# A change to a kernel

A Trainium2 kernel in raw Bass. Each change is traced through the code before it is run; then its result is given, and at the end why.

## The inputs

The reference program's inputs, by name, type and shape:

~~~text
x: float32 [6250, 64]
src: int32 [200000]
dst: int32 [200000]
edge_attr_8: float32 [200000, 8]
edge_attr_9: float32 [200000, 9]
L0_gnn_W_in: float32 [64, 64]
L0_gnn_b_in: float32 [64]
L0_gnn_W_l: float32 [3, 64, 128]
L0_gnn_b_l: float32 [3, 64]
L0_gnn_gamma_l: float32 [3, 64]
L0_gnn_beta_l: float32 [3, 64]
L1_gnn_W1: float32 [81, 128]
L1_gnn_b1: float32 [128]
L1_gnn_W2: float32 [128, 128]
L1_gnn_b2: float32 [128]
L1_gnn_W3: float32 [128, 64]
L1_gnn_b3: float32 [64]
L1_gnn_U1: float32 [128, 128]
L1_gnn_ub1: float32 [128]
L1_gnn_ln1_g: float32 [128]
L1_gnn_ln1_b: float32 [128]
L1_gnn_U2: float32 [128, 64]
L1_gnn_ub2: float32 [64]
L1_gnn_ln2_g: float32 [64]
L1_gnn_ln2_b: float32 [64]
L1_gnn_G: float32 [128, 64]
L1_gnn_gb: float32 [64]
~~~

## The kernel

This version passes the check below. Parts that the changes do not touch are left out, as marked.

~~~python
from contextlib import ExitStack
import concourse.bass as bass
from concourse import mybir
F32 = mybir.dt.float32
BF16 = mybir.dt.bfloat16
FP16 = mybir.dt.float16
I32 = mybir.dt.int32
U32 = mybir.dt.uint32
ALU = mybir.AluOpType
ACT = mybir.ActivationFunctionType
AX = mybir.AxisListType
P = 128
N_NODES, D, HID = 6250, 64, 128
N_EDGES, N_ATTR, LAYERS = 200000, 17, 3
J = -(-N_NODES // P)
NPAD = P * J
GT = 7
NG = J // GT
TB = 4
BE = TB * P
SLOTS = 4
BODY = SLOTS * BE
NB = -(-N_EDGES // BODY)
EPAD = NB * BODY
ET = EPAD // P
WD = 8
NW = NPAD // WD
WB = P // WD
WT = 3
# ... lines 30 to 32 left out
WG = 7
WQ = NW // WG
WCOLS = WD * J
WSLOTS = 4
QUAD = WSLOTS * WT
DVE_HOTS = QUAD - 1
QUADS = WB // WSLOTS
# ... lines 40 to 45 stand in the diff
LN_EPS = 1e-5
SUM_EPS = 1e-30
BIG = 1e30
DMA = 16
# ... lines 50 to 63 left out
def build(nc, x_in, dst_in, prev_in, first_in, src_in, srcl_in, attr_in, w_in, v_in, out):
    with ExitStack() as ctx:
        def sb(name, shape, dt=F32):
            return ctx.enter_context(nc.sbuf_tensor(name, shape, dt))
        def sem(name):
            return ctx.enter_context(nc.semaphore(name))
# ... lines 70 to 84 left out
        src_all = sb("src_all", [P, ET + SLOTS * TB], I32)
        xres = sb("xres", [P, J, D])
        hbuf = sb("hbuf", [P, J, D])
        ybuf = sb("ybuf", [P, J, D])
        wide = sb("wide", [P, J, P])
        ends = sb("ends", [P, J, P])
        mean, var, rstd, end_tile, end_f, start_f, has, degree = (sb(n, [P, J]) for n in (
            "mean", "var", "rstd", "end_tile", "end_f", "start_f", "has", "degree"))
        end_idx = sb("end_idx", [P, J], I32)
        stage = sb("stage", [P, 2, GT, P])
        stageT = sb("stageT", [P, 2, GT * P])
        idx = sb("idx", [P, SLOTS, TB], I32)
        win_no, win_base = sb("win_no", [P, WG], I32), sb("win_base", [P, WG])
        win_last, win_tile, win_edge = (sb(n, [P, 2 * WG]) for n in ("win_last", "win_tile", "win_edge"))
        win_int = sb("win_int", [P, 2 * WG], I32)
# ... lines 100 to 107 left out
        shift_c = sb("shift_c", [P, D])
        use_counts = sb("use_counts", [P, 1], I32)
        arena = sb("arena", [P, 20400])
        def carve(at, n, parts=P):
# ... lines 112 to 122 left out
        firsts = carve(8208, ET).bitcast(I32)
# ... lines 124 to 126 left out
        win_rows, win_end_rows = (carve(at, WG * P, WQ).bitcast(I32).rearrange("p (c e) -> p c e", c=WG)
# ... lines 128 to 130 left out
        BLK = J * P
# ... lines 132 to 140 left out
        squares = stage[:, :, :, :].rearrange("p s t f -> p (s t f)")[:, 0:WCOLS // 2].bitcast(BF16)
        first_parts = carve(2 * BLK // 2, J * PARTS * D // 2).bitcast(BF16).rearrange("p (a c) -> p a c", a=J)
        parts = carve(at, J * PARTS * D // 2).bitcast(BF16).rearrange("p (a c) -> p a c", a=J)
# ... lines 144 to 152 left out
        dst_tiles = dst_in.rearrange("o (t e) -> (o t) e", e=P)
# ... lines 154 to 156 left out
        setup = sem("setup")
        masks_ready, masks_stored = sem("masks_ready"), sem("masks_stored")
        tile_known, tile_fetched = sem("tile_known"), sem("tile_fetched")
        end_known, start_summed, ends_known = (sem(n) for n in ("end_known", "start_summed", "ends_known"))
        pack_ready, pack_stored = sem("pack_ready"), sem("pack_stored")
# ... lines 162 to 168 stand in the diff
        gran_known, gran_fetched = sem("gran_known"), sem("gran_fetched")
        ext_ready, ext_turned, diag_ready, ext_spread, way_known = (sem(n) for n in (
            "ext_ready", "ext_turned", "diag_ready", "ext_spread", "way_known"))
        keys_ready, keys_turned, keys_copied = sem("keys_ready"), sem("keys_turned"), sem("keys_copied")
        hot_ready, win_counted, block_part, block_free, bank_free = (sem(n) for n in (
            "hot_ready", "win_counted", "block_part", "block_free", "bank_free"))
# ... lines 175 to 182 stand in the diff
        attr_loaded = [sem(f"attr_loaded{k}") for k in range(SLOTS)]
        class PassSems:
            def __init__(self, tag):
                self.idx_ready = sem(tag + "idx_ready")
# ... lines 187 to 212 left out
        node_staged, node_turned, node_copied, node_product, node_used = (sem(n) for n in (
            "node_staged", "node_turned", "node_copied", "node_product", "node_used"))
# ... lines 215 to 221 stand in the diff
        alone = {e: sem("alone_" + e) for e in ("sp", "act", "pe", "pool", "dve")}
        block = ctx.enter_context(nc.Block())
        LOADS = 5
        @block.sync
        def _(sp):
            sp.sem_inc(e0.out_free, 1)
            sp.sem_inc(e1.out_free, 1)
            for t, d in ((dst_l, dst_in), (src_l, srcl_in)):
                sp.dma_start(t, d.rearrange("o (p e) -> (o p) e", p=P)).then_inc(edges_loaded, DMA)
            sp.dma_start(firsts, first_in.partition_broadcast(P)).then_inc(edges_loaded, DMA)
            sp.dma_start(prev_l, prev_in.rearrange("o (p e) -> (o p) e", p=P)).then_inc(loaded, DMA)
            sp.dma_start(xres[:, :, :], x_in).then_inc(loaded, DMA)
            sp.dma_start(weights[:, :], w_in).then_inc(loaded, DMA)
            sp.dma_start(rowvec[:, :], v_in.partition_broadcast(P)).then_inc(loaded, DMA)
            sp.dma_start(src_all[:, :], src_in).then_inc(loaded, DMA)
# ... lines 237 to 239 left out
            sp.dma_start(edge_w, bass.AP(edge_d.tensor, 0, [[GE, EROWS], [1, P]])).then_inc(rows_stored, DMA)
            sp.wait_ge(masks_ready, 2)
            for m, t in ((drop_d, drop_l), (keep_d, keep_l)):
                sp.dma_start(m[:, 0:EPAD].rearrange("o (p e) -> (o p) e", p=P), t).then_inc(masks_stored, DMA)
                sp.dma_start(m[:, EPAD:EPAD + ET], t[0:1, :]).then_inc(masks_stored, DMA)
                sp.dma_start(m[:, EPAD + ET:EPAD + BODY], t[1:2, 0:BODY - ET]).then_inc(masks_stored, DMA)
            sp.wait_ge(masks_stored, 6 * DMA)
            def store_h():
                sp.dma_start(h_tab.rearrange("(j p) d -> p j d", p=P), hbuf[:, :, :])\
                  .then_inc(h_stored, DMA)
            def store_rows(e, c, i):
# ... lines 251 to 256 left out
                sp.sem_inc(e.out_free, 1)
# ... lines 258 to 276 left out
            def by_counts():
                def store_block(j, r, n):
# ... lines 279 to 282 left out
                    sp.sem_inc(block_free, 1)
# ... lines 284 to 287 left out
                def load_block(l, j, r):
                    sp.wait_ge(block_used, l * J + j + 1)
# ... lines 290 to 292 left out
                with sp.Fori(0, LAYERS - 1) as m:
                    l = m + 1
                    sp.wait_ge(block_used, l * J + RING)
                    sp.sem_inc(alone["sp"], 1)
# ... lines 297 to 306 left out
            sp.wait_ge(x_ready, 1)
# ... lines 308 to 314 left out
            with sp.Fori(0, NB) as i:
# ... lines 316 to 319 left out
                for k in range(SLOTS):
                    sp.wait_ge(e1.scan_done, SLOTS * i + k + 1 + SLOTS)
                    sp.dma_start(segmask[:, k, :],
                                 keep_d[:, bass.ds((i + 1) * BODY + k * BE, BE)].partition_broadcast(P))\
# ... lines 324 to 329 left out
            sp.dma_start(out, xres[:, :, :]).then_inc(y_stored, DMA)
            sp.wait_ge(y_stored, DMA)
        @block.gpsimd
        def _(pool):
# ... lines 334 to 337 left out
            pool.iota(win_no[:, :], [[WQ, WG]], base=0, channel_multiplier=1).then_inc(ids_ready, 1)
# ... lines 339 to 345 left out
            pool.wait_ge(win_tile_known, 1)
            for c in range(WG):
# ... lines 348 to 358 stand in the diff
                for n in range(WT):
                    to = g * WE + n * P
# ... lines 361 to 366 stand in the diff
                                        bass.IndirectOffsetOnAxis(ap=end_idx[:, j:j + 1].bitcast(U32), axis=0))\
                    .then_inc(tile_fetched, DMA)
            pool.wait_ge(gran_fetched, WG * WT * DMA)
            pool.wait_ge(tile_fetched, J * DMA)
            def gather(e, c, i, table, width):
                for k in range(SLOTS):
                    pool.wait_ge(e.xt_done, SLOTS * c + k + 1)
                    pool.tensor_copy(idx[:, k, :], src_all[:, bass.ds(i * (SLOTS * TB) + k * TB, TB)])\
                        .then_inc(e.idx_ready, 1)
                    pool.wait_ge(e.idx_ready, SLOTS * c + k + 1)
                    pool.sem_inc(alone["pool"], 1)
                    for t in range(TB):
                        pool.indirect_dma_start(rows[:, k, t, 0:width], None, table,
                                                bass.IndirectOffsetOnAxis(ap=idx[:, k, t:t + 1].bitcast(U32), axis=0))\
                            .then_inc(e.gathered[k], DMA)
            def fetch_ends(e):
                for j in range(J):
                    pool.indirect_dma_start(ends[:, j, :], None, scan_rows,
                                            bass.IndirectOffsetOnAxis(ap=end_idx[:, j:j + 1].bitcast(U32), axis=0))\
# ... lines 386 to 389 left out
            with pool.If_eq(counts, 0):
                pool.wait_ge(ends_known, 1)
                with pool.Fori(0, LAYERS) as l:
                    pool.wait_ge(h_stored, DMA * (l + 1))
                    pool.sem_inc(alone["pool"], 1)
# ... lines 395 to 397 left out
                    pool.sem_inc(alone["pool"], 1)
# ... lines 399 to 401 left out
            with pool.Fori(0, NB) as i:
                for k in range(SLOTS):
                    pool.wait_ge(e1.idx_ready, SLOTS * i + k + 1)
                    pool.sem_inc(alone["pool"], 1)
# ... lines 406 to 413 left out
            gain, bias = (V(n).unsqueeze(1).to_broadcast([P, J, D]) for n in ("ln2_g", "ln2_b"))
            pool.tensor_tensor(hbuf[:, :, :], ybuf[:, :, :], bias, ALU.mult).then_inc(gate_scaled, 1)
            pool.wait_ge(gate_scaled, 1)
            pool.tensor_tensor(ybuf[:, :, :], ybuf[:, :, :], gain, ALU.mult).then_inc(gate_scaled, 1)
            pool.tensor_tensor(hbuf[:, :, :], hbuf[:, :, :], xres[:, :, :], ALU.add).then_inc(gate_scaled, 1)
        @block.tensor
        def _(pe):
            def turn(n, s, width):
                pe.wait_ge(node_staged, n + 1)
                pe.wait_ge(node_copied, n + 1)
                pe.sem_inc(alone["pe"], 1)
# ... lines 425 to 439 left out
            def node_phase(n0, width, products, slots=2):
                turn(n0, 0, width)
                with pe.Fori(0, NG // 2) as i:
                    for s in range(2):
                        turn(n0 + 2 * i + s + 1, 1 - s, width)
                        multiply(n0 + 2 * i + s, s, width, products, slots)
                multiply(n0 + NG - 1, 0, width, products, slots)
            pe.sem_inc(node_product, 2)
            pe.sem_inc(e0.xt_done, SLOTS)
            pe.sem_inc(e0.back_done, SLOTS)
            pe.sem_inc(e1.xt_done, SLOTS)
            pe.sem_inc(e1.back_done, SLOTS)
# ... lines 452 to 466 left out
            def by_edges():
                node_starts()
                pe.wait_ge(starts_read, 1)
                with pe.Fori(0, LAYERS) as l:
                    with pe.Fori(0, NB) as i:
                        c = l * NB + i
                        b = c * SLOTS
                        for k in range(SLOTS):
                            pe.wait_ge(e0.gathered[k], TB * DMA * (c + 1))
# ... lines 476 to 480 left out
                        for k in range(SLOTS):
                            pe.wait_ge(e0.top_done, b + k + 1)
                            pe.sem_inc(alone["pe"], 1)
                            pe.matmul(xT[k][0:D, :], neg_ident[:, :], top[:, k * BE + 1:(k + 1) * BE + 1],
                                      start=False, stop=True, skip_group_check=True).then_inc(e0.shift_done, 1)
                        for k in range(SLOTS):
                            pe.wait_ge(e0.scan_done, b + k + 1 + SLOTS)
                            pe.wait_ge(e0.out_ready, b + k + 1)
                            pe.sem_inc(alone["pe"], 1)
# ... lines 490 to 495 left out
            def by_counts():
# ... lines 497 to 504 left out
                def block_sums(j, r, rhs, a0=0, a1=J):
                    for a in range(a0, a1):
                        last = pe.matmul(ps[:, r % 2, 0:PARTS * D], blocks[:, r, a, :], rhs[:, a, :],
                                         start=(a == 0), stop=(a == J - 1), skip_group_check=True)
                    if a1 == J:
                        last.then_inc(block_used, 1)
# ... lines 511 to 523 left out
                def first_sums_ready(j):
                    pe.wait_ge(block_part, (WB // 2) * (j + 1))
                    pe.wait_ge(sums_read, j + 1)
                def later_sums(l, j, r, n):
                    pe.wait_ge(sums_read, l * J + j + 1)
                    pe.wait_ge(block_loaded[r], DMA * n)
                    block_sums(j, r, parts)
                pe.sem_inc(block_used, RING)
# ... lines 532 to 538 stand in the diff
                        for q in range(QUADS):
                            count_windows(j + 1, q)
                            if q == 0:
                                first_sums_ready(j)
                            if q < QUADS - 1:
                                block_sums(j, r, first_parts, q * J // (QUADS - 1), (q + 1) * J // (QUADS - 1))
                first_sums_ready(J - 1)
                block_sums(J - 1, 0, first_parts)
                node_starts()
# ... lines 548 to 554 stand in the diff
                            later_sums(l, RING * i + r, r, (BODIES + (r == 0)) * m + i + 1)
                    later_sums(l, J - 1, 0, (BODIES + 1) * (m + 1))
                    layer_product(l)
# ... lines 558 to 563 left out
            node_phase(G_TABLE, D, [(W("W1x"), HID)])
            with pe.Fori(0, NB) as i:
                b = i * SLOTS
                for k in range(SLOTS):
# ... lines 568 to 570 left out
                    pe.wait_ge(e1.gathered[k], TB * DMA * (i + 1))
                    for t in range(TB):
                        last = pe.matmul(xT[k][:, t * P:(t + 1) * P], rows[:, k, t, :], ident[:, :],
                                         start=False, stop=(t == TB - 1), skip_group_check=True)
# ... lines 575 to 589 left out
        def _(act):
            def copy_turned(n, s, width, **func):
                act.wait_ge(node_turned, n + 1)
                act.wait_ge(node_product, n + 1)
                act.activation(stageT[0:width, s, :], ps[0:width, 2 * s:2 * s + 2, :].rearrange("p b c -> p (b c)")[:, 0:GT * P],
                               **(func or {"func": ACT.Copy})).then_inc(node_copied, 1)
            def node_phase(n0, width, **func):
                with act.Fori(0, NG // 2) as i:
                    for s in range(2):
                        copy_turned(n0 + 2 * i + s, s, width, **func)
                copy_turned(n0 + NG - 1, 0, width, **func)
            def sqrt(n):
                act.wait_ge(var_ready, n)
                act.activation(rstd[:, :], var[:, :], ACT.Sqrt).then_inc(sd_ready, 1)
            def copy_out(e, c):
                act.wait_ge(e.out_free, c + 1)
                for k in range(SLOTS):
                    act.wait_ge(e.back_done, c * SLOTS + k + 1 + SLOTS)
                    act.activation(outrow[:, k, :, :].rearrange("p t f -> p (t f)"), back[k], ACT.Copy)\
                        .then_inc(e.out_ready, 1)
            act.sem_inc(node_copied, 2)
            act.sem_inc(e0.term_done, SLOTS)
            act.sem_inc(e0.out_ready, SLOTS)
            act.sem_inc(e1.silu2_done, SLOTS)
            act.sem_inc(e1.out_ready, SLOTS)
            act.wait_ge(nodes_ready, 1)
            act.wait_ge(edges_loaded, 3 * DMA)
            junk = ends[:, :, :].rearrange("p j f -> p (j f)")
            def search(j):
                if j >= 4:
# ... lines 620 to 626 stand in the diff
            node_phase(G_IN, D, func=ACT.Relu)
            for j in range(BEFORE, J):
                search(j)
            def layer_product(l):
                act.wait_ge(floored, l + 1)
                act.activation(ends[:, :, D:P], ends[:, :, D:P], ACT.Ln).then_inc(ln_done, 1)
                node_phase(l * NG + G_LAYER, 2 * D)
                sqrt(NORM_L + l)
            def by_edges():
                with act.Fori(0, LAYERS) as l:
                    with act.Fori(0, NB) as i:
                        c = l * NB + i
                        b = c * SLOTS
                        for k in range(SLOTS):
                            act.wait_ge(e0.fall_done, b + k + 1)
                            act.activation(bufA[0:D, k, :], bufA[0:D, k, :], ACT.Exp).then_inc(e0.decay_done, 1)
                            act.wait_ge(e0.shift_done, b + k + 1)
                            act.wait_ge(e0.scan_done, b + k + 1)
                            act.activation(bufB[0:D, k, :], xT[k][0:D, :], ACT.Exp).then_inc(e0.term_done, 1)
                        copy_out(e0, c)
                    layer_product(l)
            def by_counts():
                for n, (key, i) in enumerate((key, i) for key in (keyT_a, keyT_b.rearrange("p w i -> p i w")) for i in range(WT)):
                    act.wait_ge(keys_turned, n + 1)
                    for h, (g0, g1) in enumerate(((0, 4), (4, WG))):
                        act.activation(key[:, i, g0 * WQ:g1 * WQ], ps[:, 2 * (n % 2) + h, 0:(g1 - g0) * WQ], ACT.Copy)\
# ... lines 653 to 661 stand in the diff
                    for m in range(WB // 2):
                        two = 4 + 2 * (m % 2)
                        act.wait_ge(win_counted, WB * j + 2 * (m + 1) + WSLOTS)
                        act.activation(blocks[:, r, :, 2 * m * WD:2 * (m + 1) * WD].rearrange("p a (w d) -> p a w d", w=2),
                                       ps[:, two:two + 2, 0:WCOLS].rearrange("p w (d a) -> p a w d", a=J), ACT.Copy)\
                            .then_inc(block_part, 1)
                        act.wait_ge(block_part, (WB // 2) * j + m + 1)
                        act.sem_inc(bank_free, 1)
                        if m % 2 == 1 and not (last and m == WB // 2 - 1):
                            one_hot(QUADS * j + m // 2 + 1)
                def one_hot(n):
                    act.wait_ge(win_counted, WSLOTS * (n + 1))
                    act.activation(squares, iota_w[:, :], ACT.Square, scale=-1.0,
                                   bias=keyT_a[:, WT - 1, bass.ds(WSLOTS * n + WSLOTS - 1, 1)]).then_inc(square_ready, 1)
# ... lines 676 to 682 stand in the diff
                        fill_block(2 * i + r, r)
# ... lines 684 to 690 stand in the diff
            with act.If_ne(counts, 0):
                by_counts()
# ... lines 693 to 699 stand in the diff
                    act.wait_ge(e1.xt_done, b + k + 1 + SLOTS)
                    act.activation(bufA[:, k, :], xT[k], ACT.Silu).then_inc(e1.silu1_done, 1)
                for k in range(SLOTS):
                    act.wait_ge(e1.w2_done, b + k + 1)
                    act.wait_ge(e1.scan_done, b + k + 1)
                    act.activation(bufB[:, k, :], xT[k], ACT.Silu, bias=W("b2")).then_inc(e1.silu2_done, 1)
                copy_out(e1, i)
            node_phase(G_SUM, HID)
            node_phase(G_UPDATE, 2 * D)
            act.wait_ge(gate_in, 1)
            act.activation(ybuf[:, :, :], ybuf[:, :, :], ACT.Sigmoid).then_inc(gate_done, 1)
            sqrt(NORM_U)
            node_phase(G_OUT, HID, func=ACT.Silu, scale=W("ln1_g"), bias=W("ln1_b"))
            sqrt(NORM_O)
        @block.vector
        def _(dve):
            class Chain:
                def __init__(self, s, base=0):
                    self.s, self.base, self.n = s, base, 0
                def __call__(self, ins):
                    self.n += 1
                    ins.then_inc(self.s, 1)
                    dve.wait_ge(self.s, self.base + self.n)
            def per_node(a, n):
                return a.unsqueeze(2).to_broadcast([P, a.shape[1], n])
            def per_feature(a, reps):
                return a.unsqueeze(1).to_broadcast([P, reps, a.shape[1]])
# ... lines 727 to 736 left out
            def inverse_deviation(link, n, v, tmp, width):
                link(dve.tensor_tensor(tmp, v, v, ALU.mult))
                link(dve.tensor_reduce(var[:, :], tmp, AX.X, ALU.add))
                dve.tensor_scalar(var[:, :], var[:, :], 1.0 / width, LN_EPS, ALU.mult, ALU.add).then_inc(var_ready, 1)
                dve.wait_ge(sd_ready, n)
                link(dve.reciprocal(rstd[:, :], rstd[:, :]))
            def scale_by_rstd(link, v, width):
                link(dve.tensor_tensor(v, v, per_node(rstd[:, :], width), ALU.mult))
            def group(buf, g):
                return buf[:, bass.ds(g * GT, GT), :]
            def product(bank, cols):
                return ps[:, bank:bank + 2, :].rearrange("p b c -> p (b c)")[:, 0:GT * cols]\
                    .rearrange("p (t c) -> p t c", c=cols)
            def node_phase(n0, stage_group, use_group):
                def restage(g, s):
                    dve.wait_ge(node_turned, n0 + g - 1)
                    stage_in(g, s)
                def use(g, s):
                    dve.wait_ge(node_product, n0 + g + 3)
                    use_group(g, s).then_inc(node_used, 1)
                def stage_in(g, s):
                    stage_group(g, s).then_inc(node_staged, 1)
                stage_in(0, 0)
                stage_in(1, 1)
                with dve.Fori(0, (NG - 3) // 2) as i:
                    for s in range(2):
                        restage(2 * i + s + 2, s)
                        use(2 * i + s, s)
                restage(NG - 1, 0)
                use(NG - 3, 0)
                use(NG - 2, 1)
                use(NG - 1, 0)
                dve.wait_ge(node_used, n0 + NG + 2)
                dve.sem_inc(alone["dve"], 1)
            dve.sem_inc(node_used, 2)
            link = Chain(setup)
            dve.sem_inc(e0.scan_done, SLOTS)
# ... lines 774 to 779 stand in the diff
            link(dve.tensor_scalar(hi, src_l, 7, None, ALU.logical_shift_right))
            link(dve.scalar_tensor_tensor(pack, dst_l, float(J), hi, ALU.mult, ALU.add))
            link(dve.tensor_scalar(pack, pack, 7, None, ALU.logical_shift_left))
# ... lines 783 to 805 stand in the diff
            search_edges(0, win_rows)
            link(dve.tensor_copy(win_int[0:WQ, 0:WG], win_edge[0:WQ, 0:WG]))
            link(dve.tensor_scalar(win_int[0:WQ, 0:WG], win_int[0:WQ, 0:WG], GE.bit_length() - 1, None, ALU.logical_shift_right))
            link(dve.tensor_copy(rstd[0:WQ, 0:WG], win_int[0:WQ, 0:WG]))
# ... lines 810 to 815 stand in the diff
            dve.tensor_scalar(keep_l, starts, -1.0, 1.0, ALU.mult, ALU.add).then_inc(masks_ready, 1)
            link(dve.tensor_scalar(win_base[:, :], win_base[:, :], float(WCOLS), None, ALU.mult))
            link(dve.tensor_copy(iota_w[:, :], iota_i[:, :]))
            link(dve.tensor_copy(iota_s[:, :, :], iota_i[:, 0:P].unsqueeze(2).to_broadcast([P, P, QUAD])))
            link(dve.scalar_tensor_tensor(bound[:, :], V("gamma"), -1.0, V("gamma"), ALU.mult, ALU.max))
            babs = stage[:, 0, 0:LAYERS, 0:D]
            beta = V("beta").rearrange("p (l d) -> p l d", l=LAYERS)
            by_layer = bound[:, :].rearrange("p (l d) -> p l d", l=LAYERS)
            link(dve.scalar_tensor_tensor(babs, beta, -1.0, beta, ALU.mult, ALU.max))
            link(dve.scalar_tensor_tensor(by_layer, by_layer, NORM_MAX, babs, ALU.mult, ALU.add))
            link(dve.tensor_scalar(bound[:, :], bound[:, :], 0.5, None, ALU.mult))
# ... lines 827 to 829 left out
            in_link = Chain(chain["in"])
            dve.wait_ge(masks_stored, 6 * DMA)
            in_link(dve.tensor_copy(ybuf[:, :, :], xres[:, :, :]))
            subtract_mean(in_link, ybuf[:, :, :], D)
            inverse_deviation(in_link, NORM_IN, ybuf[:, :, :], carve(0, J * D).rearrange("p (j d) -> p j d", j=J), D)
            node_phase(G_IN, lambda g, s: dve.tensor_tensor(stage[:, s, :, 0:D], group(ybuf, g),
                                                            per_node(rstd[:, bass.ds(g * GT, GT)], D), ALU.mult),
                       lambda g, s: dve.tensor_tensor(group(hbuf, g), product(4 + 2 * s, D), per_feature(V("b_in"), GT), ALU.add))
            dve.sem_inc(h_ready, 1)
            dve.wait_ge(win_end_fetched, WG * DMA)
            search_edges(WG, win_end_rows)
            link(dve.tensor_tensor(win_edge[0:WQ, 0:WG], win_edge[0:WQ, WG:2 * WG], win_edge[0:WQ, 0:WG], ALU.subtract))
            link(dve.tensor_reduce(peak[0:WQ, 0:1], win_edge[0:WQ, 0:WG], AX.X, ALU.max))
            link(dve.tensor_scalar(peak[0:WQ, 0:1], peak[0:WQ, 0:1], float(MAX_WINDOW), None, ALU.is_gt))
            link(dve.tensor_tensor(peak[:, 3:4], peak[:, 0:1], peak[:, 1:2], ALU.add))
            def node_ends():
# ... lines 846 to 849 left out
                dve.scalar_tensor_tensor(end_f[:, :], end_tile[:, :], float(P), var[:, :], ALU.mult, ALU.add).then_inc(end_known, 1)
# ... lines 851 to 862 left out
            dve.tensor_scalar(extreme[:, D:2 * D], extreme[:, D:2 * D], -1.0, None, ALU.mult).then_inc(ext_ready, 1)
            dve.wait_ge(ext_turned, 1)
            link(dve.tensor_reduce(rstd[:, 0:1], ps[:, 0, 0:P], AX.X, ALU.max))
            dve.tensor_scalar(diag[:, :], ident[:, :], rstd[:, 0:1], None, ALU.mult).then_inc(diag_ready, 2)
# ... lines 867 to 874 left out
            dve.tensor_copy(use_counts[:, :], rstd[:, 0:1]).then_inc(way_known, 1)
# ... lines 876 to 884 left out
            def layer_tail(l):
                link = Chain(chain["l"], l * LAYER_LINKS)
                bias = rowvec[:, bass.ds(l * D + V_COLS["b_l"][0], D)]
# ... lines 888 to 901 left out
                dve.sem_inc(alone["dve"], 1)
                assert link.n == LAYER_LINKS
            def by_edges():
# ... lines 905 to 907 left out
                with dve.Fori(0, LAYERS) as l:
                    with dve.Fori(0, NB) as i:
                        c = l * NB + i
                        b = c * SLOTS
                        for k in range(SLOTS):
# ... lines 913 to 925 left out
                            dve.tensor_tensor(fall, top[:, lo:hi], top[:, lo + 1:hi + 1], ALU.subtract).then_inc(e0.diff_done, 1)
# ... lines 927 to 929 left out
                        for k in range(SLOTS):
# ... lines 931 to 937 left out
                            dve.tensor_tensor_scan(scan[0:D, lo + 1:hi + 1], bufA[0:D, k, :], bufB[0:D, k, :],
                                                   scan[0:D, lo:lo + 1], ALU.mult, ALU.add).then_inc(e0.scan_done, 1)
                        dve.wait_ge(e0.scan_done, b + SLOTS + SLOTS)
                        dve.tensor_copy(scan[0:D, 0:1], scan[0:D, BODY:BODY + 1]).then_inc(e0.scan_carried, 1)
                    link = Chain(chain["agg"], 2 * l)
                    dve.wait_ge(e0.ends_fetched, (l + 1) * (J * DMA))
                    dve.tensor_scalar(ends[:, :, D:P], ends[:, :, D:P], SUM_EPS, None, ALU.max).then_inc(floored, 1)
                    dve.wait_ge(ln_done, l + 1)
                    link(dve.tensor_tensor(ends[:, :, 0:D], ends[:, :, 0:D], ends[:, :, D:P], ALU.add))
                    link(dve.tensor_tensor(ends[:, :, 0:D], ends[:, :, 0:D], per_node(has[:, :], D), ALU.mult))
                    dve.sem_inc(alone["dve"], 1)
                    layer_tail(l)
                dve.wait_ge(h_stored, DMA * (LAYERS + 1))
            def by_counts():
                dve.wait_ge(gran_fetched, WG * WT * DMA)
                link = Chain(chain["way"], WAY_LINKS)
# ... lines 954 to 956 left out
                by_window = key_a.rearrange("p (g e) -> p g e", g=WG)
                dve.tensor_tensor(by_window, ka.rearrange("p (g e) -> p g e", g=WG),
                                  win_base[0:WQ, :].unsqueeze(2).to_broadcast([WQ, WG, WE]), ALU.subtract)\
# ... lines 960 to 974 stand in the diff
                                      ps[:, r % 2, 0:PARTS * D].rearrange("p (n d) -> p d n", n=PARTS), AX.X, ALU.add)\
                        .then_inc(sums_read, 1)
                def aggregate(l):
                    link = Chain(chain["agg"], 3 * l)
                    dve.wait_ge(sums_read, J * (l + 1) + 2)
                    dve.tensor_scalar(ends[:, :, D:P], ends[:, :, D:P], SUM_EPS, None, ALU.max).then_inc(floored, 1)
                    dve.wait_ge(ln_done, l + 1)
                    link(dve.tensor_tensor(ends[:, :, 0:D], ends[:, :, D:P], per_feature(shift_c[:, :], J), ALU.add))
                    link(dve.tensor_tensor(ends[:, :, 0:D], ends[:, :, 0:D], per_node(has[:, :], D), ALU.mult))
                    link(dve.scalar_tensor_tensor(shift_c[:, :], shift_c[:, :], 0.5, bound[:, bass.ds(l * D, D)], ALU.mult, ALU.add))
                    dve.sem_inc(alone["dve"], 1)
                def source_hots(w, slot):
                    keys = keyT_b[:, bass.ds(w, WSLOTS), :].rearrange("p w i -> p (w i)")
                    dve.tensor_tensor(hot_b[slot], iota_s[:, :, :], keys.unsqueeze(1).to_broadcast([P, P, QUAD]),
                                      ALU.is_equal).then_inc(src_hot_ready, 1)
                def one_hots(j):
                    for q in range(QUADS):
                        for s in range(WSLOTS):
# ... lines 993 to 997 left out
                            for t in range(min(WT, DVE_HOTS - WT * s)):
                                dve.tensor_scalar(hot_a[:, s, t, :], iota_w[:, :], keyT_a[:, t, bass.ds(w, 1)], None, ALU.is_equal)\
# ... lines 1000 to 1002 left out
                make_parts(0, first_parts)
                dve.sem_inc(sums_read, 2)
# ... lines 1005 to 1014 left out
                with dve.Fori(0, LAYERS - 1) as m:
                    l = m + 1
                    make_parts(l, parts)
# ... lines 1018 to 1024 left out
            counts = dve.to_reg(dve.value_load(use_counts[0:1, 0:1], min_val=0, max_val=1))
            with dve.If_ne(counts, 0):
                by_counts()
# ... lines 1028 to 1046 stand in the diff
                    dve.wait_ge(e1.xt_done, b + k + 1 + SLOTS)
                    dve.tensor_copy(idx[:, k, :], src_all[:, bass.ds((i + 1) * (SLOTS * TB) + k * TB, TB)])\
                        .then_inc(e1.idx_ready, 1)
                for k in range(SLOTS):
# ... lines 1051 to 1058 left out
                    dve.tensor_tensor_scan(scan[:, lo + 1:hi + 1], segmask[:, k, :], bufB[:, k, :], scan[:, lo:lo + 1],
                                           ALU.mult, ALU.add).then_inc(e1.scan_done, 1)
                dve.wait_ge(e1.scan_done, b + SLOTS + SLOTS)
                dve.tensor_copy(scan[:, 0:1], scan[:, BODY:BODY + 1]).then_inc(e1.scan_carried, 1)
            link = Chain(chain["s"])
            link(dve.tensor_tensor(ybuf[:, :, :], per_node(degree[:, :], D), per_feature(V("b3"), J), ALU.mult))
            dve.wait_ge(e1.ends_fetched, J * DMA)
            node_phase(G_SUM, lambda g, s: dve.tensor_tensor(stage[:, s, :, :], group(ends, g),
                                                             per_node(has[:, bass.ds(g * GT, GT)], P), ALU.mult),
                       lambda g, s: dve.tensor_tensor(group(ybuf, g), product(4 + 2 * s, D), group(ybuf, g), ALU.add))
            def stage_group(g, s):
                dve.tensor_copy(stage[:, s, :, 0:D], group(hbuf, g))
                return dve.tensor_copy(stage[:, s, :, D:2 * D], group(ybuf, g))
# ... lines 1072 to 1075 left out
            dve.sem_inc(gate_in, 1)
# ... lines 1077 to 1087 left out
            dve.tensor_tensor(xres[:, :, :], upd, hbuf[:, :, :], ALU.add).then_inc(y_ready, 1)
LAYER_LINKS = 7
WAY_LINKS = 10
def kernel(**inputs):
# ... lines 1092 to 1108 left out
    parts = {"w_l": np.concatenate([a[g0 + "W_l"][l].T for l in range(LAYERS)], axis=1), "w_in": a[g0 + "W_in"].T,
# ... lines 1110 to 1127 left out
~~~

## The check

Each version is built for the chip and then run in the instruction-level simulator with its race detector on. The run must end, and the outputs must be finite and agree with the reference within bounds. A version can fail by a data race, a semaphore race, a deadlock, NaN or inf, wrong values, a read of memory that it has not written, or a refusal by the build. The simulator fills memory that was never written with NaN and refuses most reads of bytes that still belong to an earlier tile.

## Change 1, to the kernel above

~~~diff
--- before.py
+++ after.py
@@ -40,6 +40,7 @@
 RING = 4
 BODIES = J // RING
 PARTS = 3
+HALVES = (0, (J + 1) // 2), ((J + 1) // 2, J)
 MAX_WINDOW = WE - GE + 1
 MAX_RANGE = 40.0
 NORM_MAX = 8.0
@@ -162,7 +163,7 @@
         rows_stored = sem("rows_stored")
         edges_loaded = sem("edges_loaded")
         win_tile_known, win_fetched = sem("win_tile_known"), sem("win_fetched")
-        win_end_known, win_end_fetched = sem("win_end_known"), sem("win_end_fetched")
+        win_end_known, win_end_fetched, win_searched = (sem(n) for n in ("win_end_known", "win_end_fetched", "win_searched"))
         gate_scaled = sem("gate_scaled")
         nodes_ready, nodes_searched, degrees_ready = sem("nodes_ready"), sem("nodes_searched"), sem("degrees_ready")
         node_tiles, starts_read = sem("node_tiles"), sem("starts_read")
@@ -175,8 +176,8 @@
         src_hot_ready, act_hot_ready, square_ready = (sem(n) for n in ("src_hot_ready", "act_hot_ready", "square_ready"))
         block_stored = [sem(f"block_stored{r}") for r in range(2)]
         block_loaded = [sem(f"block_loaded{r}") for r in range(RING)]
-        exp_in, exp_done, parts_ready, block_used, sums_read = (sem(n) for n in (
-            "exp_in", "exp_done", "parts_ready", "block_used", "sums_read"))
+        exp_in, exp_done, rest_ready, part_done, parts_ready, block_used, sums_read = (sem(n) for n in (
+            "exp_in", "exp_done", "rest_ready", "part_done", "parts_ready", "block_used", "sums_read"))
         floored, ln_done = sem("floored"), sem("ln_done")
         h_ready, h_stored, p_ready, p_stored = (sem(n) for n in ("h_ready", "h_stored", "p_ready", "p_stored"))
         x_ready, y_ready, y_stored = sem("x_ready"), sem("y_ready"), sem("y_stored")
@@ -215,7 +216,7 @@
         G_IN, G_LAYER = 0, NG
         G_TABLE, G_SUM, G_UPDATE, G_OUT = (NG * (1 + LAYERS + n) for n in range(4))
         e0, e1 = LayerPassSems("l0_"), MessagePassSems("l1_")
-        chain = {t: sem("chain_" + t) for t in ("in", "l", "p", "u", "o", "s", "agg", "exp", "way")}
+        chain = {t: sem("chain_" + t) for t in ("in", "l", "p", "u", "o", "s", "agg", "way")}
         var_ready, sd_ready = sem("var_ready"), sem("sd_ready")
         NORM_IN, NORM_L, NORM_P, NORM_U, NORM_O = 1, 2, 2 + LAYERS, 3 + LAYERS, 4 + LAYERS
         gate_in, gate_done, x_summed = (sem(n) for n in ("gate_in", "gate_done", "x_summed"))
@@ -348,11 +349,6 @@
                 pool.indirect_dma_start(win_rows[:, c, :], None, dst_tiles,
                                         bass.IndirectOffsetOnAxis(ap=win_int[0:WQ, c:c + 1].bitcast(U32), axis=0))\
                     .then_inc(win_fetched, DMA)
-            pool.wait_ge(win_end_known, 1)
-            for c in range(WG):
-                pool.indirect_dma_start(win_end_rows[:, c, :], None, dst_tiles,
-                                        bass.IndirectOffsetOnAxis(ap=win_int[0:WQ, WG + c:WG + c + 1].bitcast(U32), axis=0))\
-                    .then_inc(win_end_fetched, DMA)
             pool.wait_ge(gran_known, 1)
             pool.wait_ge(rows_stored, DMA)
             for g in range(WG):
@@ -361,6 +357,11 @@
                     pool.indirect_dma_start(win_edges[:, to:to + P], None, edge_w,
                                             bass.IndirectOffsetOnAxis(ap=gran[0:WQ, g, n:n + 1].bitcast(U32), axis=0))\
                         .then_inc(gran_fetched, DMA)
+            pool.wait_ge(win_end_known, 1)
+            for c in range(WG):
+                pool.indirect_dma_start(win_end_rows[:, c, :], None, dst_tiles,
+                                        bass.IndirectOffsetOnAxis(ap=win_int[0:WQ, WG + c:WG + c + 1].bitcast(U32), axis=0))\
+                    .then_inc(win_end_fetched, DMA)
             pool.wait_ge(tile_known, 1)
             for j in range(J):
                 pool.indirect_dma_start(wide[:, j, :].bitcast(I32), None, dst_tiles,
@@ -532,7 +533,7 @@
                 pe.sem_inc(win_counted, WSLOTS)
                 for q in range(QUADS):
                     count_windows(0, q)
-                pe.wait_ge(parts_ready, PARTS)
+                pe.wait_ge(parts_ready, 2)
                 with pe.Fori(0, J // 2) as i:
                     for r in range(2):
                         j = 2 * i + r
@@ -548,7 +549,7 @@
                 layer_product(0)
                 with pe.Fori(0, LAYERS - 1) as m:
                     l = m + 1
-                    pe.wait_ge(parts_ready, PARTS * (l + 1))
+                    pe.wait_ge(parts_ready, 2 * (l + 1))
                     pe.sem_inc(alone["pe"], 1)
                     with pe.Fori(0, BODIES) as i:
                         for r in range(RING):
@@ -620,7 +621,13 @@
                     act.wait_ge(nodes_searched, j - 3)
                 act.activation(junk[:, (j % 4) * ET:(j % 4 + 1) * ET], firsts, ACT.Sign, bias=after_node[:, j:j + 1],
                                accum_out=sign_sum[:, j:j + 1]).then_inc(nodes_searched, 1)
-            BEFORE = 36
+            for g in range(WG):
+                act.activation(junk[:, (g % 4) * ET:(g % 4 + 1) * ET], firsts, ACT.Sign, bias=win_last[:, WG + g:WG + g + 1],
+                               accum_out=win_tile[:, WG + g:WG + g + 1]).then_inc(win_searched, 1)
+                if g >= 3:
+                    act.wait_ge(win_searched, g - 2)
+            act.wait_ge(win_searched, WG)
+            BEFORE = 28
             for j in range(BEFORE):
                 search(j)
             sqrt(NORM_IN)
@@ -653,9 +660,14 @@
                             .then_inc(keys_copied, 1)
                 act.sem_inc(block_free, 2)
                 act.sem_inc(bank_free, WSLOTS // 2)
-                def exponential(l):
-                    act.wait_ge(exp_in, l + 1)
-                    act.activation(ybuf[:, :, :], ybuf[:, :, :], ACT.Exp).then_inc(exp_done, 1)
+                def exponential(l, out):
+                    for n, (a, b) in enumerate(HALVES):
+                        act.wait_ge(exp_in, 2 * l + n + 1)
+                        act.activation(ends[:, a:b, 0:D], ybuf[:, a:b, :], ACT.Exp)
+                        act.activation(out[:, a:b, 0:D], ybuf[:, a:b, :], ACT.Exp).then_inc(exp_done, 1)
+                    for n, (a, b) in enumerate(HALVES):
+                        act.wait_ge(rest_ready, 2 * l + n + 1)
+                        act.activation(out[:, a:b, D:2 * D], ybuf[:, a:b, :], ACT.Copy).then_inc(part_done, 1)
                 def fill_block(j, r, last=False):
                     act.wait_ge(block_free, j + 1)
                     act.wait_ge(block_used, j + RING - 1)
@@ -676,7 +688,7 @@
                     act.wait_ge(square_ready, n + 1)
                     act.activation(hot_a[:, WSLOTS - 1, WT - 1, :], squares, ACT.Relu, scale=-1.0, bias=ones[:, 0:1])\
                         .then_inc(act_hot_ready, 1)
-                exponential(0)
+                exponential(0, first_parts)
                 one_hot(0)
                 with act.Fori(0, J // 2) as i:
                     for r in range(2):
@@ -684,7 +696,7 @@
                 fill_block(J - 1, 0, last=True)
                 layer_product(0)
                 with act.Fori(0, LAYERS - 1) as m:
-                    exponential(m + 1)
+                    exponential(m + 1, parts)
                     layer_product(m + 1)
             act.wait_ge(way_known, 1)
             counts = act.to_reg(act.value_load(use_counts[0:1, 0:1], min_val=0, max_val=1))
@@ -693,7 +705,7 @@
             with act.Else():
                 by_edges()
             sqrt(NORM_P)
-            node_phase(G_TABLE, D)
+            node_phase(G_TABLE, D, func=ACT.Relu)
             with act.Fori(0, NB) as i:
                 b = i * SLOTS
                 for k in range(SLOTS):
@@ -774,6 +786,9 @@
             dve.sem_inc(e1.scan_done, SLOTS)
             dve.wait_ge(ids_ready, 4)
             link(dve.tensor_copy(node_no[:, :], end_idx[:, :]))
+            link(dve.tensor_copy(win_base[:, :], win_no[:, :]))
+            link(dve.tensor_scalar(win_last[:, 0:WG], win_base[:, :], float(WD), -1.0, ALU.mult, ALU.add))
+            link(dve.tensor_scalar(win_last[:, WG:2 * WG], win_base[:, :], -float(WD), -(WD - 0.5), ALU.mult, ALU.add))
             dve.tensor_scalar(after_node[:, :], node_no[:, :], -1.0, -0.5, ALU.mult, ALU.add).then_inc(nodes_ready, 1)
             dve.wait_ge(edges_loaded, 3 * DMA)
             hi = starts.bitcast(I32)
@@ -783,23 +798,16 @@
             link(dve.tensor_scalar(hi, src_l, P - 1, None, ALU.bitwise_and))
             dve.tensor_tensor(pack, pack, hi, ALU.bitwise_or).then_inc(pack_ready, 1)
             dve.wait_ge(pack_ready, 1)
-            link(dve.tensor_copy(win_base[:, :], win_no[:, :]))
-            link(dve.tensor_scalar(win_last[:, 0:WG], win_base[:, :], float(WD), -1.0, ALU.mult, ALU.add))
-            link(dve.tensor_scalar(win_last[:, WG:2 * WG], win_base[:, :], float(WD), WD - 1.0, ALU.mult, ALU.add))
             junk = hbuf[:, :, :].rearrange("p j d -> p (j d)")[:, 0:ET]
-            def search_tiles(a):
-                for c in range(a, a + WG):
-                    link(dve.tensor_scalar(junk, firsts, win_last[:, c:c + 1], 0.0, ALU.is_le, ALU.add,
-                                           accum_out=win_tile[:, c:c + 1]))
-                link(dve.tensor_scalar(win_tile[:, a:a + WG], win_tile[:, a:a + WG], -1.0, 0.0, ALU.add, ALU.max))
-                return dve.tensor_copy(win_int[:, a:a + WG], win_tile[:, a:a + WG])
+            for c in range(WG):
+                link(dve.tensor_scalar(junk, firsts, win_last[:, c:c + 1], 0.0, ALU.is_le, ALU.add, accum_out=win_tile[:, c:c + 1]))
+            link(dve.tensor_scalar(win_tile[:, 0:WG], win_tile[:, 0:WG], -1.0, 0.0, ALU.add, ALU.max))
+            dve.tensor_copy(win_int[:, 0:WG], win_tile[:, 0:WG]).then_inc(win_tile_known, 1)
             def search_edges(a, tile_rows):
                 to = win_edge[0:WQ, a:a + WG]
                 link(dve.tensor_tensor(win_upto, tile_rows, win_last[0:WQ, a:a + WG].unsqueeze(2).to_broadcast([WQ, WG, P]), ALU.is_le))
                 link(dve.tensor_reduce(to, win_upto, AX.X, ALU.add))
                 link(dve.scalar_tensor_tensor(to, win_tile[0:WQ, a:a + WG], float(P), to, ALU.mult, ALU.add))
-            search_tiles(0).then_inc(win_tile_known, 1)
-            search_tiles(WG).then_inc(win_end_known, 1)
             link(dve.tensor_copy(step_f[:, :], step_i[:, :]))
             dve.wait_ge(win_tile_known, 1)
             dve.wait_ge(win_fetched, WG * DMA)
@@ -810,6 +818,12 @@
             link(dve.tensor_tensor(gran_f[0:WQ, :, :], rstd[0:WQ, 0:WG].unsqueeze(2).to_broadcast([WQ, WG, WT]),
                                    step_f[0:WQ, :].unsqueeze(1).to_broadcast([WQ, WG, WT]), ALU.add))
             dve.tensor_copy(gran[0:WQ, :, :], gran_f[0:WQ, :, :]).then_inc(gran_known, 1)
+            last_tile = win_tile[:, WG:2 * WG]
+            dve.wait_ge(win_searched, WG)
+            link(dve.tensor_scalar(win_last[:, WG:2 * WG], win_last[:, WG:2 * WG], -1.0, -0.5, ALU.mult, ALU.add))
+            link(dve.tensor_scalar(last_tile, last_tile, -0.5, ET / 2 - 1.0, ALU.mult, ALU.add))
+            link(dve.tensor_scalar(last_tile, last_tile, 0.0, None, ALU.max))
+            dve.tensor_copy(win_int[:, WG:2 * WG], last_tile).then_inc(win_end_known, 1)
             dve.wait_ge(loaded, LOADS * DMA)
             link(dve.tensor_tensor(starts, dst_l, prev_l, ALU.not_equal))
             dve.tensor_scalar(drop_l, starts, -BIG, None, ALU.mult).then_inc(masks_ready, 1)
@@ -960,15 +974,16 @@
                     .then_inc(keys_ready, 1)
                 dve.tensor_copy(key_b, kb).then_inc(keys_ready, 1)
                 def make_parts(l, out):
-                    link = Chain(chain["exp"], 2 * l)
-                    dve.tensor_tensor(ybuf[:, :, :], hbuf[:, :, :], per_feature(shift_c[:, :], J), ALU.subtract).then_inc(exp_in, 1)
-                    dve.wait_ge(exp_done, l + 1)
-                    for n in range(PARTS):
-                        part = out[:, :, n * D:(n + 1) * D]
-                        dve.tensor_copy(part, ybuf[:, :, :]).then_inc(parts_ready, 1)
-                        if n < PARTS - 1:
-                            dve.wait_ge(parts_ready, PARTS * l + n + 1)
-                            link(dve.tensor_tensor(ybuf[:, :, :], ybuf[:, :, :], part, ALU.subtract))
+                    part = [out[:, :, n * D:(n + 1) * D] for n in range(PARTS)]
+                    for a, b in HALVES:
+                        dve.tensor_tensor(ybuf[:, a:b, :], hbuf[:, a:b, :], per_feature(shift_c[:, :], b - a), ALU.subtract)\
+                            .then_inc(exp_in, 1)
+                    for n, (a, b) in enumerate(HALVES):
+                        dve.wait_ge(exp_done, 2 * l + n + 1)
+                        dve.tensor_tensor(ybuf[:, a:b, :], ends[:, a:b, 0:D], part[0][:, a:b, :], ALU.subtract).then_inc(rest_ready, 1)
+                    for n, (a, b) in enumerate(HALVES):
+                        dve.wait_ge(part_done, 2 * l + n + 1)
+                        dve.tensor_tensor(part[2][:, a:b, :], ybuf[:, a:b, :], part[1][:, a:b, :], ALU.subtract).then_inc(parts_ready, 1)
                 def read_sums(l, j, r):
                     dve.wait_ge(block_used, l * J + j + 1 + RING)
                     dve.tensor_reduce(ends[:, bass.ds(j, 1), D:P].rearrange("p o d -> p (o d)"),
@@ -1028,19 +1043,21 @@
             with dve.Else():
                 by_edges()
             link = Chain(chain["p"])
-            dve.tensor_tensor(xres[:, :, :], xres[:, :, :], hbuf[:, :, :], ALU.add).then_inc(x_ready, 1)
+            dve.tensor_tensor(ybuf[:, :, :], xres[:, :, :], hbuf[:, :, :], ALU.add).then_inc(x_ready, 1)
             dve.wait_ge(x_ready, 1)
-            link(dve.tensor_copy(ybuf[:, :, :], xres[:, :, :]))
             subtract_mean(link, ybuf[:, :, :], D)
             inverse_deviation(link, NORM_P, ybuf[:, :, :], wide[:, :, 0:D], D)
-            scale_by_rstd(link, ybuf[:, :, :], D)
             dve.memset(scan[:, 0:1], 0.0).then_inc(e1.scan_carried, 1)
-            link(dve.tensor_scalar(hbuf[:, :, :], ybuf[:, :, :], 0.0, None, ALU.max))
-            node_phase(G_TABLE, lambda g, s: dve.tensor_copy(stage[:, s, :, 0:D], group(hbuf, g)),
+            node_phase(G_TABLE, lambda g, s: dve.tensor_tensor(stage[:, s, :, 0:D], group(ybuf, g),
+                                                               per_node(rstd[:, bass.ds(g * GT, GT)], D), ALU.mult),
                        lambda g, s: dve.tensor_tensor(group(wide, g), product(4 + 2 * s, HID), per_feature(V("b1"), GT), ALU.add))
             dve.sem_inc(p_ready, 1)
+            link(dve.tensor_copy(idx[:, :, :].rearrange("p k t -> p (k t)"), src_all[:, 0:SLOTS * TB]))
+            dve.sem_inc(e1.idx_ready, SLOTS)
+            link(dve.tensor_tensor(xres[:, :, :], xres[:, :, :], hbuf[:, :, :], ALU.add))
+            scale_by_rstd(link, ybuf[:, :, :], D)
+            link(dve.tensor_scalar(hbuf[:, :, :], ybuf[:, :, :], 0.0, None, ALU.max))
             dve.tensor_tensor(xres[:, :, :], xres[:, :, :], hbuf[:, :, :], ALU.add).then_inc(x_summed, 1)
-            dve.tensor_copy(idx[:, :, :].rearrange("p k t -> p (k t)"), src_all[:, 0:SLOTS * TB]).then_inc(e1.idx_ready, SLOTS)
             with dve.Fori(0, NB) as i:
                 b = i * SLOTS
                 for k in range(SLOTS):
~~~

### Trace

1. The diff, in order:
 - Adds `HALVES` = (0,25),(25,49).
 - Adds semaphores `win_searched`, `rest_ready`, `part_done`; drops `chain["exp"]`.
 - Pool: the `win_end_rows` fetch moves behind the `gran` fetches.
 - PE: `parts_ready` targets become 2 and 2*(l+1).
 - ACT: seven Sign searches into `win_tile[:, WG:]`; `BEFORE` 36 to 28.
 - ACT: `exponential(l, out)` writes `ends[:, :, 0:D]` and parts 0 and 1; `node_phase(G_TABLE)` uses Relu.
 - DVE: `win_base`/`win_last` move ahead of `nodes_ready`; the end-tile search leaves DVE and a conversion block follows `gran_known`.
 - DVE: `make_parts` works in halves.
 - DVE tail: `x_ready` goes on a `ybuf` add, stage is scaled by `rstd`, and the `xres`/`hbuf` work and the `idx` copy move after `p_ready`.

2. Is `win_last` written before ACT reads it as bias? DVE runs `wait_ge(ids_ready, 4)`, then three linked instructions, and only then increments `nodes_ready`. ACT has `wait_ge(nodes_ready, 1)` and `edges_loaded, 3 * DMA`. The old `win_base` copy of `win_no` had no other wait on the iotas than `ids_ready, 4`, with every line between printed, so that wait covers the moved copy too.

3. The junk ring on ACT: NB=98, EPAD=200704, ET=1568, and 4*1568=6272=J*P, so four slots fill `ends` exactly. g=0..3 use slots 0..3. After g=3 the wait is 1, so g=4 rewrites slot 0 once search 0 is done. After g=5 the wait is 3, so g=6 rewrites slot 2 after search 2. The wait for 7 precedes `search(0)`. No slot is rewritten early.

4. Values: the bias is -8w-7.5, so Sign is +1 for firsts>8w+7 and otherwise -1, never 0. The sum is 1568-2c, where c counts firsts<=8w+7. `-0.5*sum + ET/2 - 1` = c-1, then max with 0, as the old code had. The restored `win_last` is 8w+7.5-0.5=8w+7, the old WD-1 form. For w=0 that is 7, for w=783 it is 6271. All are exact in fp32.

5. Does DVE rewrite `win_last[:, WG:]` under ACT's reads? `dve.wait_ge(win_searched, WG)` comes first. ACT writes `win_tile` columns 7..13 while DVE accumulates columns 0..6, so the bytes are disjoint. Later readers in `search_edges(WG, ...)` follow linked writes.

6. Can the Pool move make a cycle? Pool waits `gran_known`, `rows_stored`, then `win_end_known`. DVE gives `gran_known` before it waits `win_searched`, and ACT reaches 7 using only step 2's waits. DVE's `win_end_fetched` wait comes after `win_end_known`. No cycle forms. As to bytes, the carve offsets are left out. The old code left both fetch groups in flight together and waited for `win_end_fetched` only just before `search_edges(WG)`, so an alias written between would already have been unordered; the new interval lies inside the old one.

7. `BEFORE`=28: searches 28..48 run after `node_phase`; j=28 waits `nodes_searched` 25. All 49 still run, and DVE's input phase depends only on `sqrt` and `copy_turned`.

8. `make_parts`, l=0: DVE writes `ybuf` 0:25 (`exp_in` 1) and 25:49 (`exp_in` 2). ACT waits 1, writes Exp to `ends`, then Exp to `out` with `exp_done` 1; likewise 2. DVE waits `exp_done` 1, writes the rest into `ybuf` (`rest_ready` 1), then half 2. ACT waits `rest_ready` 1, copies part 1, `part_done` 1. DVE waits `part_done` 1 and writes part 2, `parts_ready` 1; then 2. For l=2 the targets are 5 and 6 throughout, and PE waits 6. Every counter gets exactly two per layer, and neither engine waits on something later in its own stream.

9. The first Exp, into `ends`, has no increment. Is it finished when `exp_done` lets DVE read `ends` and overwrite `ybuf`? Both are on ACT, and "PSUM — Partial Sum Buffer" in the Trainium skill calls the ScalarE queue strict FIFO with engine-attached updates on completion. The second activation writes after the first in that stream, and the unchanged `stage_group` relies on the same shape: a first copy without increment, a second one carrying it. The suspicion closes.

10. Same-engine RAW on DVE: part 2 reads `ybuf` written by the subtraction. The path `rest_ready` → ACT → `part_done` → DVE orders it. PE's reads of parts 0 and 1 are ordered by `part_done` and then `parts_ready`.

11. Does ACT now write `first_parts` (arena 6272..10976) or `parts` too early? `firsts` at 8208..9776 lies under `first_parts`. ACT's own searches are over, and the key transposes have been waited for as `keys_turned` 6 before `exponential(0)`. DVE's readers precede `exp_in`. At layer 1 PE's last `block_used` reaches DVE through the wait in `read_sums`, which precedes `exp_in`. The offset of `parts` is left out, yet all later-layer ring blocks lie elsewhere, since they are live with it.

12. Is `ends[:, :, 0:D]` free? `read_sums` writes only D:P. `aggregate` writes 0:D after `sums_read`, which follows PE's parts wait and hence DVE's reads. The next layer's ACT write waits `exp_in`, after `layer_tail`.

13. Arithmetic: part0=bf16(e), rest=e-part0, part1=bf16(rest), part2=bf16(rest-part1). That is the old split; both Exps take the same input. The bf16 outputs are in SBUF, so no PSUM dtype rule applies.

14. Tail: `ybuf`=xres+h; centred; stage=`ybuf*rstd`; ACT's Relu on the transposed copy gives the old relu(norm). Afterwards xres+=h with the old `hbuf`, `ybuf*=rstd`, `hbuf`=relu, xres+=hbuf. `rstd` is untouched between, since the next `sqrt` waits `var_ready` for NORM_U. Each dependent pair is linked.

15. Does early `idx_ready` expose anything? The `idx` copy is linked before `sem_inc(e1.idx_ready, SLOTS)`, so the Pool values 1..4 mean finished data. The next increment waits `e1.xt_done`, behind those gathers. Gathers may now overlap the `xres`, `hbuf` and `ybuf` work, which are tensors of their own. `p_ready` still follows the finished `wide`. What SP does on `x_ready` is partly left out; the printed SP read of `xres` is the final store.

16. Weighing: the riskiest new access is DVE's read of `ends[:, a:b, 0:D]` from an activation with no increment. It is closed by `.then_inc(exp_done, 1)` on the following ACT instruction. No count, value or order was found broken, so the forecast is a pass, with residual risk in the unprinted carves.

Verdict before the run: it passes the check (chance of passing: 87 in 100).

### Result

The version passed the check.

## Why change 1 passed

A near version failed with a data race:

~~~text
RaceCondition: Single-core race (core 0)
WRITE(win_last) without proper synchronization with prior op READ(win_last) which is Activation instruction #1, but this WRITE is only synchronized with Activation instructions through #0.
Prior Instruction I-3074 : ACT Activation wait:S[edges_loaded]>=48 out=[dt.float32@ends_set:[[6272, 128], [1, 1568]], dt.float32@win_tile_set+7:[[14, 128], [1, 1]]] in=[dt.int32@arena_set+8208:[[20400, 128], [1, 1568]], dt.float32@win_last_set+7:[[14, 128], [1, 1]], 1, 0] func=ActivationFunctionType.Sign  update:S[win_searched]++1
[cut]
~~~

From that version to this one:

~~~diff
--- before.py
+++ after.py
@@ -820,6 +820,6 @@
             dve.tensor_copy(gran[0:WQ, :, :], gran_f[0:WQ, :, :]).then_inc(gran_known, 1)
             last_tile = win_tile[:, WG:2 * WG]
+            dve.wait_ge(win_searched, WG)
             link(dve.tensor_scalar(win_last[:, WG:2 * WG], win_last[:, WG:2 * WG], -1.0, -0.5, ALU.mult, ALU.add))
-            dve.wait_ge(win_searched, WG)
             link(dve.tensor_scalar(last_tile, last_tile, -0.5, ET / 2 - 1.0, ALU.mult, ALU.add))
             link(dve.tensor_scalar(last_tile, last_tile, 0.0, None, ALU.max))
~~~

The easiest place to break is the in-place rewrite of `win_last[:, WG:2 * WG]` on DVE. The change hands the end-tile search to ACT. ACT reads each of these columns as the bias of a Sign search, while DVE later turns the negated values back into 8w+7 in the same bytes. Those two engines share no queue order.

The line that keeps it right is `dve.wait_ge(win_searched, WG)`. Each of the seven searches carries `.then_inc(win_searched, 1)`, so the value 7 means that all bias reads and all `accum_out` writes are done.

The near version differs only in placing that wait after the `win_last` rewrite. Its message names WRITE(win_last) against READ(win_last) by I-3074, a Sign activation with bias at `win_last_set+7` and accumulator at `win_tile_set+7`, which is the search for g=0. In that version the wait still guarded `last_tile`, so only the bias bytes were exposed.

The rule comes from the message and the code: a write must be ordered behind another engine's earlier read of the same bytes. The Trainium skill's architecture overview agrees that engines run in parallel and meet only through semaphores. A late search with a flipped bias would count the wrong tiles; that is not run.

On a chip. No chip run of this version is shown, and a pass in the simulator leaves that open.

The trace in hindsight. Step 5 decided it: it asked whether DVE rewrites `win_last[:, WG:]` under ACT's reads and closed that with the `win_searched` wait, the line the near version misplaces. Step 16 ranked the `ends` read as riskier; the near run does not test that one. Recounted: bias -8w-7.5, sum 1568-2c, result c-1, junk slots 4*1568=6272, `first_parts` 6272 to 10976, counters 5 and 6 at l=2. Two details are false, without effect on the verdict. Step 2 counts three linked instructions between the `ids_ready` wait and `nodes_ready`; there are four, the `node_no` copy and the three moved ones. Step 1 says that the `idx` copy moves after `p_ready`; it already stood there, and it now moves ahead of the `xres` adds. The other steps hold on the printed code. Steps 6 and 11 rested partly on left-out carves (`win_end_rows`, `parts`, the ring blocks), and step 15 on left-out SP lines after `x_ready`. The pass settles these doubts for the simulator only.

To carry over. When a search moves to another engine and its operand column is later rewritten in place, check that the wait on the reader's semaphore stands before the rewrite of the input, as well as before the use of the result.
